# A change to a kernel

A Trainium2 kernel in raw Bass. Each change is traced through the code before it is run; then its result is given, and at the end why.

## The inputs

From the reference program:

~~~python
kernel_name = 'mk_dlrm_tower_d1_rec_r8_a99a77'
~~~

The reference program's inputs, by name, type and shape:

~~~text
dense_ctx: float32 [2048, 16]
ids: int32 [2048, 32]
tbl_0: float32 [125000, 64]
tbl_1: float32 [1000, 64]
tbl_2: float32 [1000, 64]
tbl_3: float32 [1000, 64]
tbl_4: float32 [12500, 64]
tbl_5: float32 [1250, 64]
tbl_6: float32 [12500, 64]
tbl_7: float32 [1250, 64]
tbl_8: float32 [1250, 64]
tbl_9: float32 [1000, 64]
tbl_10: float32 [1000, 64]
tbl_11: float32 [125000, 64]
tbl_12: float32 [12500, 64]
tbl_13: float32 [125000, 64]
tbl_14: float32 [12500, 64]
tbl_15: float32 [1000, 64]
tbl_16: float32 [1000, 64]
tbl_17: float32 [12500, 64]
tbl_18: float32 [12500, 64]
tbl_19: float32 [12500, 64]
tbl_20: float32 [1250, 64]
tbl_21: float32 [12500, 64]
tbl_22: float32 [1000, 64]
tbl_23: float32 [1000, 64]
tbl_24: float32 [1250, 64]
tbl_25: float32 [1000, 64]
tbl_26: float32 [1000, 64]
tbl_27: float32 [1000, 64]
tbl_28: float32 [1250, 64]
tbl_29: float32 [1250, 64]
tbl_30: float32 [1250, 64]
tbl_31: float32 [1000, 64]
W_top1: float32 [512, 512]
b_top1: float32 [512]
W_top2: float32 [512, 256]
b_top2: float32 [256]
W_top3: float32 [256, 1]
L0_rec_w: float32 [496, 64, 64]
~~~

## The kernel

This version passes the check below.

~~~python
from contextlib import ExitStack
import concourse.bass as bass
from concourse import mybir
BATCH, FIELDS, EMBED, CTX = 2048, 32, 64, 16
HID1, HID2 = 512, 256
P = 128
TILE = 512
TILES = BATCH // TILE
SUBS = TILE // P
DUOS = FIELDS // 2
PAIRS = FIELDS * (FIELDS - 1) // 2
KTILES = 4
MLP_STEPS = HID1 // P + HID2 // P + 1
GATHERS = 16 * 2 * SUBS
def pair_index(i, j):
    return i * (FIELDS - 1) - i * (i - 1) // 2 + j - i - 1
def order_units():
    units = [(m, q) for m in range(DUOS - 2, 0, -1) for q in range(DUOS - 1, m, -1)]
    units += [(m, m) for m in range(DUOS - 2, -1, -2)]
    return units + [(0, q) for q in range(DUOS - 1, 0, -1)]
UNITS = order_units()
NUNIT = len(UNITS)
FIRST_OF_DUO = [min(u for u, mq in enumerate(UNITS) if m in mq or (mq[0] == mq[1] == m - 1)) for m in range(DUOS)]
FINAL_OF_DUO = [max(u for u, mq in enumerate(UNITS) if m in mq or (mq[0] == mq[1] == m - 1)) for m in range(DUOS)]
ROUND = 4
ROUNDS = NUNIT // ROUND
ROUNDS_KT = ROUNDS // KTILES
W_PARTS = [(a, min(a + 16, NUNIT)) for a in (0, 1, 3, 6, 10, 15, 21)] + [(a, a + 20) for a in (28, 48, 68, 88, 108)]
W_PARTS = [(a, b) for (a, _), (b, _) in zip(W_PARTS, W_PARTS[1:] + [(NUNIT, 0)])]
MAIN = 3
E_SLOTS = 24
G_SLOTS = 8
LEAD = 6
MLP_AFTER = {4 * (n + 1): n for n in range(MLP_STEPS)}
def z_row(u, x, upper):
    kt, c = divmod(2 * u + x, 64)
    s, g = divmod(c, 4)
    return kt * P + 32 * g + 2 * s + upper
def w1_rows():
    rows, ctx = [0] * (KTILES * P), 0
    for u, (m, q) in enumerate(UNITS):
        for x in range(2):
            for upper in range(2):
                if m != q:
                    rows[z_row(u, x, upper)] = pair_index(2 * m + x, 2 * q + upper)
                elif upper != x:
                    k = m + 1 - x
                    rows[z_row(u, x, upper)] = pair_index(2 * k, 2 * k + 1)
                else:
                    rows[z_row(u, x, upper)] = PAIRS + ctx
                    ctx += 1
    return rows
def order_events():
    due = {}
    for t in range(TILES):
        for j in range(DUOS):
            m = DUOS - 1 - j
            lead = LEAD if t else (1 if j > 6 else 0)
            at = t * NUNIT + FIRST_OF_DUO[m] - lead
            if t and j < 4:
                at -= 2 * (3 - j)
            due.setdefault(max(at, 0), []).append(("duo", t, m))
    ev = []
    for t in range(TILES):
        for u in range(NUNIT):
            ev += due.get(t * NUNIT + u, [])
            ev.append(("unit", t, u))
            if u % ROUND == ROUND - 1:
                r = t * ROUNDS + u // ROUND - 1
                if r >= 0:
                    ev.append(("reduce", r // ROUNDS, r % ROUNDS))
                    if r % ROUNDS_KT == ROUNDS_KT - 1:
                        ev.append(("z", r // ROUNDS, r % ROUNDS // ROUNDS_KT))
            elif t and u % ROUND == 1 and u // ROUND + 1 in range(2, MLP_STEPS + 2):
                ev.append(("mlp", t - 1, u // ROUND - 1))
    ev += [("reduce", TILES - 1, ROUNDS - 1), ("z", TILES - 1, KTILES - 1)]
    return ev + [("mlp", TILES - 1, n) for n in range(MLP_STEPS)]
EVENTS = order_events()
EVICTED = {}
for _e in EVENTS:
    if _e[0] in ("duo", "mlp"):
        EVICTED[_e] = len(EVICTED) + 1
def dlrm_tower(nc, const, ids, wsrc, w1, w2, w3, b1, b2, ctx_t, tables, out):
    F32, I32 = mybir.dt.float32, mybir.dt.int32
    ALU, ACT = mybir.AluOpType, mybir.ActivationFunctionType
    LOW, UP = slice(0, EMBED), slice(EMBED, P)
    with ExitStack() as stack:
        def sb(name, shape, dt=F32):
            return stack.enter_context(nc.sbuf_tensor(name, shape, dt))
        def sem(name):
            return stack.enter_context(nc.semaphore(name))
        const_sb = sb("const_sb", [P, const.shape[1]])
        ident = const_sb[:, 0:P]
        sel = const_sb[:, P:P + 62]
        ctx_sel = const_sb[0:CTX, P + 62:].rearrange("p (g n) -> p g n", n=32)
        idx = sb("idx", [P, TILES, FIELDS * SUBS], I32)
        emb = sb("emb", [P, G_SLOTS, SUBS, P])
        e_t = sb("e_t", [P, E_SLOTS, TILE])
        w_sb = sb("w_sb", [P, NUNIT, P])
        prod = sb("prod", [P, 4 * ROUND, TILE])
        ctx_y = sb("ctx_y", [33, BATCH])
        ctx_sb, y_sb = ctx_y[0:CTX, :], ctx_y[32:33, :]
        z_sb = sb("z_sb", [P, KTILES, TILE])
        h1 = sb("h1", [P, HID1 // P, TILE])
        h2 = sb("h2", [P, HID2 // P, TILE])
        w1_sb = sb("w1_sb", [P, KTILES, HID1])
        w2_sb = sb("w2_sb", [P, HID1 // P, HID2])
        w3_sb = sb("w3_sb", [P, HID2 // P])
        b1_sb = sb("b1_sb", [P, HID1 // P])
        b2_sb = sb("b2_sb", [P, HID2 // P])
        main_ps = stack.enter_context(nc.psum_tensor("main_ps", [P, 2 * MAIN, TILE], F32))
        z_ps = stack.enter_context(nc.psum_tensor("z_ps", [P, TILE], F32))
        x_ps = stack.enter_context(nc.psum_tensor("x_ps", [P, TILE], F32))
        const_in = sem("const_in")
        mlp_in = sem("mlp_in")
        ctx_in = sem("ctx_in")
        idx_in = [sem("idx_first"), sem("idx_rest")]
        w_in = [sem(f"w_in{k}") for k in range(len(W_PARTS))]
        gathered = [sem(f"gathered{s}") for s in range(G_SLOTS)]
        transposed = sem("transposed")
        evicted = sem("evicted")
        mains = sem("mains")
        products = sem("products")
        reduced = sem("reduced")
        z_out = sem("z_out")
        mlp_ps = sem("mlp_ps")
        y_out = sem("y_out")
        block = stack.enter_context(nc.Block())
        def duo_number(t, m):
            return DUOS * t + DUOS - 1 - m
        def e_duo(t, m, n=1):
            s = duo_number(t, m) % E_SLOTS
            return e_t[:, s:s + n, :]
        def mlp_bank(t, n):
            return main_ps[:, n, :] if t == TILES - 1 and n < 2 * MAIN else x_ps[:, :]
        @block.gpsimd
        def _(pool):
            pool.wait_ge(idx_in[0], 16)
            pool.nop(nofuse=True)
            for t in range(TILES):
                if t == 1:
                    pool.wait_ge(idx_in[1], 16)
                    pool.nop(nofuse=True)
                for m in range(DUOS - 1, -1, -1):
                    n = duo_number(t, m)
                    if n >= G_SLOTS:
                        pool.wait_ge(transposed, n - G_SLOTS + 1)
                        pool.nop(nofuse=True)
                    for odd in range(2):
                        f = 2 * m + odd
                        for s in range(SUBS):
                            pool.indirect_dma_start(
                                out=emb[:, n % G_SLOTS, s, odd * EMBED:(odd + 1) * EMBED], out_offset=None,
                                in_=tables[f], in_offset=bass.IndirectOffsetOnAxis(
                                    ap=idx[:, t, f * SUBS + s:f * SUBS + s + 1], axis=0),
                            ).then_inc(gathered[n % G_SLOTS], 16)
            for s in range(G_SLOTS):
                pool.wait_ge(gathered[s], GATHERS * (TILES * DUOS // G_SLOTS))
        @block.sync
        def _(sp):
            sp.dma_start(idx[:, 0, :], ids[:, 0, :]).then_inc(idx_in[0], 16)
            sp.dma_start(const_sb[:, :], const).then_inc(const_in, 16)
            for k, (a, b) in enumerate(W_PARTS):
                sp.dma_start(w_sb[:, a:b, :], wsrc[:, a:b, :]).then_inc(w_in[k], 16)
                if k == 6:
                    sp.dma_start(idx[:, 1:, :], ids[:, 1:, :]).then_inc(idx_in[1], 16)
                    sp.dma_start(ctx_sb[:, :], ctx_t).then_inc(ctx_in, 16)
            for dst, src in ((w1_sb, w1), (w2_sb, w2)):
                sp.dma_start(dst[:, :, :], src).then_inc(mlp_in, 16)
            for dst, src in ((w3_sb, w3), (b1_sb, b1), (b2_sb, b2)):
                sp.dma_start(dst[:, :], src).then_inc(mlp_in, 16)
            sp.wait_ge(evicted, EVICTED["mlp", TILES - 1, MLP_STEPS - 1])
            sp.dma_start(out, y_sb[:, :]).then_inc(y_out, 16)
            sp.wait_ge(y_out, 16)
        @block.tensor
        def _(pe):
            def transpose_duo(t, m):
                n = duo_number(t, m)
                pe.wait_ge(gathered[n % G_SLOTS], GATHERS * (n // G_SLOTS + 1))
                before = EVICTED["duo", t, m] - 1
                if before:
                    pe.wait_ge(evicted, before)
                for s in range(SUBS):
                    last = nc.tensor.transpose(x_ps[:, s * P:(s + 1) * P], emb[:, n % G_SLOTS, s, :], ident)
                last.then_inc(transposed, 1)
            def main_products(t, u):
                m, q = UNITS[u]
                for d in range(DUOS):
                    if FIRST_OF_DUO[d] == u:
                        pe.wait_ge(evicted, EVICTED["duo", t, d])
                for k, (a, _) in enumerate(W_PARTS):
                    if t == 0 and u == a:
                        pe.wait_ge(w_in[k], 16)
                done = NUNIT * t + u - MAIN + 1
                if done > 0:
                    pe.wait_ge(products, done)
                slot = 2 * ((NUNIT * t + u) % MAIN)
                even, odd = (e_duo(t, m + 1), e_duo(t, m)) if m == q else (e_duo(t, m), e_duo(t, m))
                nc.tensor.matmul(main_ps[:, slot, :], w_sb[LOW, u, :], even[LOW, 0, :], start=True, stop=True)
                nc.tensor.matmul(main_ps[:, slot + 1, :], w_sb[UP, u, :], odd[UP, 0, :], start=True, stop=True)\
                  .then_inc(mains, 1)
            def reduce_round(t, r):
                kt = r // ROUNDS_KT
                if r % ROUNDS_KT == 0 and KTILES * t + kt > 0:
                    pe.wait_ge(z_out, KTILES * t + kt)
                pe.wait_ge(products, NUNIT * t + ROUND * (r + 1))
                if r == ROUNDS - 1 and t == 0:
                    pe.wait_ge(ctx_in, 16)
                for k in range(2 * ROUND):
                    c = 2 * ROUND * (r % ROUNDS_KT) + k
                    s, g = divmod(c, 4)
                    last = nc.tensor.matmul(z_ps[32 * g:32 * g + 32, :], sel[:, 30 - 2 * s:62 - 2 * s],
                                            prod[:, 2 * ROUND * (r % 2) + k, :], start=(s == 0), stop=(s == 15 and r < ROUNDS - 1))
                if r == ROUNDS - 1:
                    for g in range(4):
                        last = nc.tensor.matmul(z_ps[32 * g:32 * g + 32, :], ctx_sel[:, g, :],
                                                ctx_sb[:, t * TILE:(t + 1) * TILE], start=False, stop=True)
                last.then_inc(reduced, 1)
            def mlp(t, n):
                bank = mlp_bank(t, n)
                if t == 0 and n == 0:
                    pe.wait_ge(mlp_in, 5 * 16)
                pe.wait_ge(evicted, EVICTED["mlp", t, 0] - 1 if t == TILES - 1 and n else EVICTED["mlp", t, n] - 1)
                if t == TILES - 1:
                    pe.wait_ge(products, NUNIT * TILES)
                if n < HID1 // P:
                    w, x, m = w1_sb, z_sb, n
                elif n < MLP_STEPS - 1:
                    w, x, m = w2_sb, h1, n - HID1 // P
                else:
                    w, x, m = w3_sb, h2, 0
                depth = HID2 // P if x is h2 else KTILES
                for k in range(depth):
                    if n == 0 and k in (0, KTILES - 1):
                        pe.wait_ge(z_out, KTILES * (t + 1) - (k == 0))
                    if n == HID1 // P:
                        pe.wait_ge(evicted, EVICTED["mlp", t, k])
                    if x is h2:
                        pe.wait_ge(evicted, EVICTED["mlp", t, HID1 // P + k])
                        lhs, dst = w3_sb[:, k:k + 1], bank[0:1, :]
                    else:
                        lhs, dst = w[:, k, m * P:(m + 1) * P], bank[:, :]
                    last = nc.tensor.matmul(dst, lhs, x[:, k, :], start=(k == 0), stop=(k == depth - 1))
                last.then_inc(mlp_ps, 1)
            pe.wait_ge(const_in, 16)
            for kind, t, n in EVENTS:
                if kind == "duo":
                    transpose_duo(t, n)
                elif kind == "unit":
                    main_products(t, n)
                elif kind == "reduce":
                    reduce_round(t, n)
                elif kind == "mlp":
                    mlp(t, n)
        @block.vector
        def _(dve):
            for t in range(TILES):
                for u, (m, q) in enumerate(UNITS):
                    n = NUNIT * t + u
                    dve.wait_ge(mains, n + 1)
                    if n >= 2 * ROUND:
                        dve.wait_ge(reduced, n // ROUND - 1)
                    e_q = e_duo(t, m + 1, 2) if m == q else e_duo(t, q).to_broadcast([P, 2, TILE])
                    slot, s = 2 * (n % MAIN), 2 * (n % (2 * ROUND))
                    nc.vector.tensor_tensor(prod[:, s:s + 2, :], main_ps[:, slot:slot + 2, :], e_q, ALU.mult)\
                      .then_inc(products, 1)
        @block.scalar
        def _(act):
            def keep_duo(t, m):
                act.wait_ge(transposed, duo_number(t, m) + 1)
                past = duo_number(t, m) - E_SLOTS
                if past >= 0:
                    act.wait_ge(products, NUNIT * (past // DUOS) + FINAL_OF_DUO[DUOS - 1 - past % DUOS] + 1)
                nc.scalar.activation(e_duo(t, m)[:, 0, :], x_ps[:, :], ACT.Copy).then_inc(evicted, 1)
            def z_tile(t, kt):
                act.wait_ge(reduced, ROUNDS * t + ROUNDS_KT * (kt + 1))
                if kt == 0 and t > 0:
                    act.wait_ge(mlp_ps, MLP_STEPS * (t - 1) + HID1 // P)
                nc.scalar.activation(z_sb[:, kt, :], z_ps[:, :], ACT.Copy).then_inc(z_out, 1)
            def mlp(t, n):
                if t == 0 and n == 0:
                    act.wait_ge(mlp_in, 5 * 16)
                act.wait_ge(mlp_ps, MLP_STEPS * t + n + 1)
                bank = mlp_bank(t, n)
                if n < HID1 // P:
                    ins = nc.scalar.activation(h1[:, n, :], bank[:, :], ACT.Relu, bias=b1_sb[:, n:n + 1])
                elif n < MLP_STEPS - 1:
                    m = n - HID1 // P
                    ins = nc.scalar.activation(h2[:, m, :], bank[:, :], ACT.Relu, bias=b2_sb[:, m:m + 1])
                else:
                    ins = nc.scalar.activation(y_sb[:, t * TILE:(t + 1) * TILE], bank[0:1, :], ACT.Copy)
                ins.then_inc(evicted, 1)
            for kind, t, n in EVENTS:
                if kind == "duo":
                    keep_duo(t, n)
                elif kind == "z":
                    z_tile(t, n)
                elif kind == "mlp":
                    mlp(t, n)
def kernel(**inputs):
    import numpy as np
    import concourse.bacc as bacc
    from concourse.bass_utils import run_bass_kernel_spmd
    nc = bacc.Bacc("TRN2", target_bir_lowering=False, num_devices=1)
    a = {k: np.asarray(v) for k, v in inputs.items()}
    rows = w1_rows()
    const = np.zeros((P, P + 62 + 32 * 4), np.float32)
    const[:, :P] = np.eye(P, dtype=np.float32)
    const[:EMBED, P + 30] = 1
    const[EMBED:, P + 31] = 1
    for f in range(CTX):
        g, n = divmod(rows.index(PAIRS + f) % P, 32)
        const[f, P + 62 + 32 * g + n] = 1
    pair = a["L0_rec_w"]
    w = np.zeros((P, NUNIT, P), np.float32)
    for u, (m, q) in enumerate(UNITS):
        if m != q:
            for x in range(2):
                for upper in range(2):
                    w[64 * x:64 * x + 64, u, 64 * upper:64 * upper + 64] = pair[pair_index(2 * m + x, 2 * q + upper)]
        else:
            w[:64, u, 64:] = pair[pair_index(2 * m + 2, 2 * m + 3)]
            w[64:, u, :64] = pair[pair_index(2 * m, 2 * m + 1)].T
    arrays = {
        "const": const,
        "ids": a["ids"].reshape(TILES, SUBS, P, FIELDS).transpose(2, 0, 3, 1).reshape(P, TILES, FIELDS * SUBS),
        "w": w,
        "w1": a["W_top1"][rows].reshape(KTILES, P, HID1).transpose(1, 0, 2),
        "w2": a["W_top2"].reshape(HID1 // P, P, HID2).transpose(1, 0, 2),
        "w3": a["W_top3"].reshape(HID2 // P, P).T,
        "b1": a["b_top1"].reshape(HID1 // P, P).T,
        "b2": a["b_top2"].reshape(HID2 // P, P).T,
        "ctx": a["dense_ctx"].T,
    }
    for f in range(FIELDS):
        arrays[f"tbl_{f}"] = a[f"tbl_{f}"]
    arrays = {f"in_{k}": np.ascontiguousarray(v) for k, v in arrays.items()}
    ap = {k: nc.dram_tensor(k, v.shape, mybir.dt.from_np(v.dtype), kind="ExternalInput").ap()
          for k, v in arrays.items()}
    out = nc.dram_tensor("out_y", (1, BATCH), mybir.dt.float32, kind="ExternalOutput").ap()
    dlrm_tower(nc, ap["in_const"], ap["in_ids"], ap["in_w"], ap["in_w1"], ap["in_w2"], ap["in_w3"], ap["in_b1"],
               ap["in_b2"], ap["in_ctx"], [ap[f"in_tbl_{f}"] for f in range(FIELDS)], out)
    r = run_bass_kernel_spmd(nc, [arrays], core_ids=[0])
    return r.results[0]["out_y"].reshape(BATCH, 1)
~~~

## The check

Each version is built for the chip and then run in the instruction-level simulator with its race detector on. The run must end, and the outputs must be finite and agree with the reference within bounds. A version can fail by a data race, a semaphore race, a deadlock, NaN or inf, wrong values, a read of memory that it has not written, or a refusal by the build. The simulator fills memory that was never written with NaN and refuses most reads of bytes that still belong to an earlier tile. The race detector takes semaphore waits and drains, with what follows from them, as order. Queue order serves between TensorE's matmuls and transposes, except in the row-tile case below; on another engine it does not order a compute instruction's write after an earlier compute instruction's read, whatever the distance. It also counts as data races, when nothing orders them, two engines on one PSUM bank and 32-partition quadrant, reads included; two matmuls from different row tiles of one tiling mode into one bank and quadrant; and two Pool instructions in which different Q7 cores both read or both write the same 16 partitions, the cores being counted from each operand's start partition. A wait on an engine's compute instruction covers its earlier compute instructions. Most reads of SBUF or PSUM bytes last written under another tensor's name are refused, padding included.

## Change 1, to the kernel above

~~~diff
--- before.py
+++ after.py
@@ -22,16 +22,17 @@
 NUNIT = len(UNITS)
 FIRST_OF_DUO = [min(u for u, mq in enumerate(UNITS) if m in mq or (mq[0] == mq[1] == m - 1)) for m in range(DUOS)]
 FINAL_OF_DUO = [max(u for u, mq in enumerate(UNITS) if m in mq or (mq[0] == mq[1] == m - 1)) for m in range(DUOS)]
-ROUND = 4
+ROUND = 8
 ROUNDS = NUNIT // ROUND
 ROUNDS_KT = ROUNDS // KTILES
 W_PARTS = [(a, min(a + 16, NUNIT)) for a in (0, 1, 3, 6, 10, 15, 21)] + [(a, a + 20) for a in (28, 48, 68, 88, 108)]
 W_PARTS = [(a, b) for (a, _), (b, _) in zip(W_PARTS, W_PARTS[1:] + [(NUNIT, 0)])]
 MAIN = 3
-E_SLOTS = 24
-G_SLOTS = 8
+P_SLOTS = 12
+LAG = 4
+E_SLOTS = 20
+G_SLOTS = 4
 LEAD = 6
-MLP_AFTER = {4 * (n + 1): n for n in range(MLP_STEPS)}
 def z_row(u, x, upper):
     kt, c = divmod(2 * u + x, 64)
     s, g = divmod(c, 4)
@@ -65,14 +66,14 @@
         for u in range(NUNIT):
             ev += due.get(t * NUNIT + u, [])
             ev.append(("unit", t, u))
-            if u % ROUND == ROUND - 1:
+            if u % ROUND == LAG - 1:
                 r = t * ROUNDS + u // ROUND - 1
                 if r >= 0:
                     ev.append(("reduce", r // ROUNDS, r % ROUNDS))
                     if r % ROUNDS_KT == ROUNDS_KT - 1:
                         ev.append(("z", r // ROUNDS, r % ROUNDS // ROUNDS_KT))
-            elif t and u % ROUND == 1 and u // ROUND + 1 in range(2, MLP_STEPS + 2):
-                ev.append(("mlp", t - 1, u // ROUND - 1))
+            elif t and u % 4 == 1 and LAG < u < 4 * MLP_STEPS + 6 and (u - 5) // 4 >= 0:
+                ev.append(("mlp", t - 1, (u - 5) // 4))
     ev += [("reduce", TILES - 1, ROUNDS - 1), ("z", TILES - 1, KTILES - 1)]
     return ev + [("mlp", TILES - 1, n) for n in range(MLP_STEPS)]
 EVENTS = order_events()
@@ -97,7 +98,7 @@
         emb = sb("emb", [P, G_SLOTS, SUBS, P])
         e_t = sb("e_t", [P, E_SLOTS, TILE])
         w_sb = sb("w_sb", [P, NUNIT, P])
-        prod = sb("prod", [P, 4 * ROUND, TILE])
+        prod = sb("prod", [P, 2 * P_SLOTS, TILE])
         ctx_y = sb("ctx_y", [33, BATCH])
         ctx_sb, y_sb = ctx_y[0:CTX, :], ctx_y[32:33, :]
         z_sb = sb("z_sb", [P, KTILES, TILE])
@@ -210,7 +211,7 @@
                     c = 2 * ROUND * (r % ROUNDS_KT) + k
                     s, g = divmod(c, 4)
                     last = nc.tensor.matmul(z_ps[32 * g:32 * g + 32, :], sel[:, 30 - 2 * s:62 - 2 * s],
-                                            prod[:, 2 * ROUND * (r % 2) + k, :], start=(s == 0), stop=(s == 15 and r < ROUNDS - 1))
+                                            prod[:, (2 * (NUNIT * t + ROUND * r) + k) % (2 * P_SLOTS), :], start=(s == 0), stop=(s == 15 and r < ROUNDS - 1))
                 if r == ROUNDS - 1:
                     for g in range(4):
                         last = nc.tensor.matmul(z_ps[32 * g:32 * g + 32, :], ctx_sel[:, g, :],
@@ -258,10 +259,10 @@
                 for u, (m, q) in enumerate(UNITS):
                     n = NUNIT * t + u
                     dve.wait_ge(mains, n + 1)
-                    if n >= 2 * ROUND:
-                        dve.wait_ge(reduced, n // ROUND - 1)
+                    if n >= P_SLOTS:
+                        dve.wait_ge(reduced, (n - P_SLOTS) // ROUND + 1)
                     e_q = e_duo(t, m + 1, 2) if m == q else e_duo(t, q).to_broadcast([P, 2, TILE])
-                    slot, s = 2 * (n % MAIN), 2 * (n % (2 * ROUND))
+                    slot, s = 2 * (n % MAIN), 2 * (n % P_SLOTS)
                     nc.vector.tensor_tensor(prod[:, s:s + 2, :], main_ps[:, slot:slot + 2, :], e_q, ALU.mult)\
                       .then_inc(products, 1)
         @block.scalar
~~~

### Trace

1. Hunks in order.
   - Constants: `ROUND` 4→8, new `P_SLOTS = 12`, `LAG = 4`, `E_SLOTS` 24→20, `G_SLOTS` 8→4, `MLP_AFTER` removed.
   - `order_events`: reduce and z events move to `u % ROUND == LAG - 1`; the mlp events get a new condition and number.
   - `prod`: shape becomes `[P, 24, TILE]`.
   - `reduce_round`: the read of `prod` is indexed modulo 24.
   - Vector: new wait on `reduced`, new write slot in `prod`.

2. Derived counts. `UNITS` holds 105 + 8 + 15 = 128 entries. `ROUNDS` = 16 and `ROUNDS_KT` = 4. In a reduce, `c = 16 * (r % 4) + k` with k in 0..15, so c runs over 0..63 per z tile. `s == 0` holds for c = 0..3 (one start per quadrant), and `s == 15` for c = 60..63. `MLP_AFTER` is read nowhere, so its removal changes nothing.

3. Space. `prod` goes from 16 to 24 blocks of 2048 bytes, +16384. `e_t` loses 4 × 2048 = 8192, and `emb` loses 4 slots × 4 × 128 × 4 = 8192. The net change is 0 bytes per partition.

4. Does the reduce read the block the Vector engine wrote? Unit n writes block `2 * (n % 12)`, which equals 2n mod 24. The reduce reads `(2 * (128t + 8r) + k) % 24`. For t=0, r=1: 16..23, then 0..7, which are units 8..15 at blocks 16,18,20,22,0,2,4,6. For t=1, r=0: 256 % 24 = 16, and unit 128 has 128 % 12 = 8, block 16. They agree.

5. Is a `prod` block overwritten before it is read? Unit n replaces unit n-12, which sits in round (n-12)//8. The wait is `reduced >= (n - P_SLOTS) // ROUND + 1`, exactly that round's completion. For n=12: 1; for n=19: 1; for n=20: 2; for n=511: 499//8 + 1 = 63. `dve.wait_ge(reduced, ...)` closes the overwrite.

6. Can those waits cycle? Reduce r is issued on PE after unit 8r+11, which needs `products >= 8r+9`. The last unit behind that count is 8r+8, which needs `reduced >= (8r-4)//8 + 1 = r`, already given by rounds 0..r-1. Reduce r itself needs only 8r+8 products. For r=0, PE has issued units 0..11 and no `reduced` wait applies. No cycle.

7. z events. `("z", ...)` follows the reduce with r % 4 == 3. ACT waits `reduced >= 16t + 4(kt+1)`, and the next tile's first reduce waits `z_out`. Tile 0's last reduce (r=15) and z(0,3) come at t=1, u=3, ahead of mlp(0,0) at u=5, whose waits are z_out 3 and 4. Consistent.

8. `G_SLOTS` = 4. Pool waits `transposed >= n - 3` before refilling slot n % 4, while PE waits `128 * (n // 4 + 1)`. The final wait is 128 × 16 per slot. Each slot's semaphore completes one generation before the next is issued, because the transpose waited for all of it. Closed.

9. `E_SLOTS` = 20. The diagonal read `e_duo(t, m + 1, 2)` starts at number 16t+14-m with m even, so the slot is even and at most 18, and never wraps. Overwriting: for t=1, j=4, past = 0 (m=15), whose last unit is 113; ACT waits `products >= 114`. The event sits before unit 128, so PE has already issued unit 113. For j=15, past is j'=11, last unit 124, with the event near u=106 of the next tile. Both are satisfied without later PE work. ACT's copy is covered by the `products` wait; PE reads finished because the product waited on `mains`.

10. mlp events. The condition is `u % 4 == 1 and LAG < u < 4 * MLP_STEPS + 6 and (u - 5) // 4 >= 0`. `MLP_STEPS` = 4+2+1 = 7, so the bound is u < 34. Values of u: 5, 9, 13, 17, 21, 25, 29, 33. Numbers: 0, 1, 2, 3, 4, 5, 6, 7. The old test, `u // ROUND + 1 in range(2, 9)`, stopped at u=29. There is now an eighth event `("mlp", t-1, 7)` for t = 1, 2, 3.

11. Does the extra event crash the build? `EVICTED` is filled from `EVENTS`, so the key exists. In PE's `mlp(0, 7)` the else branch picks `w3_sb, h2, 0`, recomputes the output row into `x_ps` after waiting for all prior evictions, and increments `mlp_ps`. ACT waits `mlp_ps >= 7*0 + 8`, correct for t=0, and rewrites the same y values. That repetition alone is harmless.

12. Does the count stay aligned? After tile 0, `mlp_ps` is 8, not 7. At tile 2, u=5, ACT's `mlp(1, 0)` waits `mlp_ps >= MLP_STEPS * 1 + 0 + 1 = 8`. The extra step already supplied that. PE's matmuls for (1,0) produce increment 9. The wait therefore no longer covers the matmul whose result ACT reads.

13. Does another wait order them? ACT's preceding events are z(1,3), waiting `reduced >= 32` (PE at u=3), and duo j=5 of tile 2 (at u=4), waiting `transposed`. Both are PE instructions ahead of mlp(1,0). PE still has units 4 and 5 and the four matmuls to issue. PE's own wait is `evicted >= EVICTED["mlp",1,0] - 1`, which does not include ACT's read. So the PE write of `x_ps` and ACT's `activation(h1[:, 0, :], bank[:, :], ...)` are unordered on one bank, over all quadrants. The Trainium skill's PSUM page says such an overlap of two engines on one bank and quadrant is a collision.

14. Consequences downstream. The offset grows to 2 and 3 in later tiles, so each ACT mlp step reads a stale `x_ps`. `z_tile(2, 0)` waits 7+4 = 11, one step short of the last z_sb reader. The shifted `mlp_ps` waits become looser, so none of them hangs. The final out DMA waits `EVICTED["mlp", 3, 6]`, which is still reached, since the tail uses `range(MLP_STEPS)`.

15. Weighing. The ring, the slot counts and the space all hold. The certain fault is the off-by-one bound `4 * MLP_STEPS + 6`, which shifts `mlp_ps` from the second tile's MLP on. `mlp_ps` has one incrementer in PE order, so the fault is not two increments competing for a wait; it is an unordered PSUM read against a write. Wrong values would follow, but the race detector should report the `x_ps` conflict first.

Verdict before the run: it fails with a data race (chance of passing: 3 in 100).

### Result

The version failed with a data race.

~~~text
PsumBankConflict: PSUM bank conflict (core 0): PE WRITE(x_ps) and the earlier Activation READ(x_ps) both use PSUM bank 7, partitions 0-31, and nothing orders them: the earlier instruction is Activation instruction #55 and engine PE is only synchronized with Activation instructions through #54.
Prior Instruction I-6701 : ACT Activation wait:S[mlp_ps]>=8 out=[dt.float32@h1_set:[[2048, 128], [1, 512]]] in=[dt.float32@x_ps_set:[[512, 128], [1, 512]], dt.float32@b1_sb_set:[[4, 128], [1, 1]], 1, 0] func=ActivationFunctionType.Relu  update:S[evicted]++1
Current Instruction I-3412 :  PE Matmult wait:S[z_out]>=7 out=[dt.float32@x_ps_set:[[512, 128], [1, 512]]] in=[dt.float32@z_sb_set:[[2048, 128], [1, 512]], dt.float32@w1_sb_set:[[2048, 128], [1, 128]]] start_tensor_calc=True stop_tensor_calc=False tile_size=(128, 128) tile_position=(0, 0) 
~~~

## Trying a fix

Steps 10 to 13 found it: the bound `4 * MLP_STEPS + 6` admits u=33. In the message, Activation's `mlp_ps>=8` and PE's `z_out>=7` both belong to `mlp(1, 0)`; instruction #55 reads bank 7, which I-3412 writes. Seven steps per tile must be restored.

~~~diff
--- before.py
+++ after.py
@@ -73,5 +73,5 @@
                     if r % ROUNDS_KT == ROUNDS_KT - 1:
                         ev.append(("z", r // ROUNDS, r % ROUNDS // ROUNDS_KT))
-            elif t and u % 4 == 1 and LAG < u < 4 * MLP_STEPS + 6 and (u - 5) // 4 >= 0:
+            elif t and u % 4 == 1 and LAG < u < 4 * MLP_STEPS + 5 and (u - 5) // 4 >= 0:
                 ev.append(("mlp", t - 1, (u - 5) // 4))
     ev += [("reduce", TILES - 1, ROUNDS - 1), ("z", TILES - 1, KTILES - 1)]
~~~

The bound becomes u < 33, so the steps fall at u = 5 to 29 and are numbered 0 to 6. Each tile then adds seven to `mlp_ps`, and both the MLP waits and the `z_tile` wait line up again. No byte or slot count changes. The ring of 12, the 20 embedding slots and the 4 gather slots recount cleanly; the remaining risk is a fault there that the early stop hid. Chance of passing: 95 in 100.

The patched version passed the check.

The pass confirms the seven-step bound, in the simulator's check; the patched version was not run on a chip. The patch cures the fault: it removes the surplus event and adds no wait. It gives up no part of the change, only a repeated computation of the output row. The ring of `prod`, the wait on `reduced` and the smaller slot counts passed together; no run tested one of them alone.

## Why change 1 failed

The deciding rules are two. A wait for at least a count covers the intended producer only while the earlier tiles together have raised the semaphore by no more than the wait allows for them, here `MLP_STEPS` per tile; with fewer increments it waits longer than meant, or never ends. And the check, like the Trainium skill's page "PSUM — Partial Sum Buffer", requires order between two engines on one bank and quadrant.

Before the change the steps stopped at u = 29, seven per tile, so ACT's wait reached PE's last matmul of the same step. A chip would be harmed: ACT may read the bank before or during the matmuls, and for an overlap the page gives a collision error and wrong data.

The trace in hindsight. Steps 10, 12 and 13, which decide the case, hold. Step 10 decided it by listing the eight values of u; steps 12 and 13 then named the wait and the pair on `x_ps`. Step 14 rightly counts `z_tile(2, 0)` as one step short, since the last `z_sb` reader of tile 1 gives the 12th increment. That short count opens no hazard of its own, which step 14 leaves out: `z_tile(2, 0)` first waits `reduced >= 36`, which PE raises at u = 35, after all of tile 1's MLP.

Step 14 is wrong to say that each ACT step in the later tiles reads a stale `x_ps`: in the last tile steps 0 to 5 read banks of `main_ps`, by `mlp_bank`. The patched version's pass also settles, for the simulator, the doubts closed in steps 3 to 9: space, the 12-unit `prod` ring, its `reduced` waits, and the smaller `E_SLOTS` and `G_SLOTS`. The deciding lines were all printed.

To carry over. When a schedule condition that emits counted steps is rewritten, list every value it admits and compare the number per tile with the constant that the waits multiply by. One surplus increment can satisfy the next tile's wait early.
